# A change to a kernel

A Trainium2 kernel in raw Bass. Each change is traced through the code before it is run; then its result is given, and at the end why.

## The inputs

From the reference program:

~~~python
kernel_name = 'mk_decoder_postln_d1_seqx_r4_000eb5'
~~~

The reference program's inputs, by name, type and shape:

~~~text
x: float32 [1, 2048, 256]
ctx_1024: float32 [1, 1601, 256]
L0_attn_Wq: float32 [256, 512]
L0_attn_Wk: float32 [256, 512]
L0_attn_Wv: float32 [256, 512]
L0_attn_Wo: float32 [512, 256]
L0_attn_bo: float32 [256]
L0_xattn_Wq: float32 [256, 256]
L0_xattn_bq: float32 [256]
L0_xattn_Wk: float32 [256, 256]
L0_xattn_bk: float32 [256]
L0_xattn_Wv: float32 [256, 256]
L0_xattn_bv: float32 [256]
L0_xattn_Wo: float32 [256, 256]
L0_xattn_bo: float32 [256]
L0_ffn_gate_w: float32 [16, 256]
L0_ffn_w1: float32 [16, 128, 256]
L0_ffn_w3: float32 [16, 128, 256]
L0_ffn_w2: float32 [16, 256, 128]
L0_ffn_sw1: float32 [128, 256]
L0_ffn_sw3: float32 [128, 256]
L0_ffn_sw2: float32 [256, 128]
~~~

## The kernel

This version passes the check below. Parts that the changes do not touch are left out, as marked.

~~~python
from contextlib import ExitStack
import concourse.bass as bass
from concourse import mybir
F32 = mybir.dt.float32
BF16 = mybir.dt.bfloat16
ALU = mybir.AluOpType
ACT = mybir.ActivationFunctionType
X = mybir.AxisListType.X
P = 128
SEQ, DIM = 2048, 256
KEYS = 1601
TILES = SEQ // P
CHUNK = 512
CHUNKS = SEQ // CHUNK
TPC = CHUNK // P
DK = DIM // P
S_HEADS, S_DH = 8, 64
S_HID = S_HEADS * S_DH
SF = S_HID // P
S_SCALE = S_DH ** -0.5
C_HEADS, C_DH = 16, 16
C_SCALE = C_DH ** -0.5
GROUP = 4
GROUPS = C_HEADS // GROUP
KT = -(-KEYS // P)
LASTK = KEYS - (KT - 1) * P
VW = P // GROUP
SPLIT = 6
LEVELS = 3
SROWS = SPLIT * C_DH
Q_LEVEL = (0, 0, 0, 1, 1, 2)
K_LEVEL = (0, 1, 2, 0, 1, 0)
PIECES = 4
PW = -(-KEYS // PIECES)
UNITS = TPC * GROUP * PIECES
LEAD = KT + 3
EXPERTS, HID, TOPK = 16, 128, 4
FFN = EXPERTS + 1
EPS = 1e-5
def krows(kt):
    return P if kt < KT - 1 else LASTK
def piece(n):
    at = 0 if n == 0 else PW + (n - 1) * (PW - 1)
    return at, PW if n == 0 else PW - 1
assert sum(piece(n)[1] for n in range(PIECES)) == KEYS and LASTK > 0
def decoder_layer(nc, a, out):
    with ExitStack() as ctx:
        def sb(name, shape, dt=F32):
            return ctx.enter_context(nc.sbuf_tensor(name, shape, dt))
        def sem(name):
            return ctx.enter_context(nc.semaphore(name))
        kparts_d = nc.dram_tensor("kparts_d", (LEVELS, DIM, KEYS), BF16).ap()
        qparts_d = nc.dram_tensor("qparts_d", (LEVELS, DIM, SEQ), BF16).ap()
        psum = ctx.enter_context(nc.psum_tensor("psum", [P, 8 * CHUNK], F32))
        def bank(n, w=1):
            return psum[:, n * CHUNK:(n + w) * CHUNK]
        x_sb = sb("x_sb", [P, TILES, DIM])
        xT = sb("xT", [P, DK, SEQ])
# ... lines 59 to 63 left out
        ident = sb("ident", [P, P])
# ... lines 65 to 67 left out
        meanvar = sb("meanvar", [P, TPC, 2])
        var_eps = sb("var_eps", [P, TPC])
        rstd = sb("rstd", [P, TPC])
        bq_c = sb("bq_c", [P, DK])
        bk_c = sb("bk_c", [P, DK])
        small = sb("small", [P, 64])
        mpart = sb("mpart", [P, TPC * GROUP, PIECES])
        negmax = sb("negmax", [P, TPC * GROUP])
        nres = sb("nres", [P, TPC * GROUP])
        mlev = sb("mlev", [P, TPC, LEVELS, GROUP], BF16)
        maxT = sb("maxT", [LEVELS * GROUP, 2, CHUNK], BF16)
        region1 = sb("region1", [P, C_HEADS * (KEYS + 1) // 2 + KT * C_HEADS * VW])
        ekT = region1[:, 0:SF * SEQ].rearrange("p (f n) -> p f n", f=SF)
        v_s = region1[:, SF * SEQ:2 * SF * SEQ].rearrange("p (t n) -> p t n", t=TILES)
        KW = C_HEADS * KEYS // 2
        kstack = region1[:, 0:KW].bitcast(BF16).rearrange("p (h n) -> p h n", h=C_HEADS)
        vals = region1[:, KW:KW + KT * C_HEADS * VW].rearrange("p (t h w) -> p t h w", t=KT, h=C_HEADS)
        region2 = sb("region2", [P, 4 * CHUNK // 2 * GROUP + 3 * GROUP * CHUNK])
        def r2(at, n):
            return region2[:, at:at + n]
# ... lines 88 to 94 left out
        qnorm = r2(1024, 2 * S_HID).rearrange("p (b n) -> p b n", b=2)
        qsT = r2(2048, 2 * S_HID).rearrange("p (b n) -> p b n", b=2)
# ... lines 97 to 109 left out
        def r3(at, n, **k):
            return region3[:, at:at + n]
        wq_s, wk_s, wv_s = (r3(1024 * n, 1024).rearrange("p (k n) -> p k n", k=DK) for n in range(3))
        wo_s = r3(3072, 1024).rearrange("p (f n) -> p f n", f=SF)
        fold = r3(4096, 1024).rearrange("p (f n) -> p f n", f=SF)
        ctxT = r3(5120, DK * KEYS).rearrange("p (k n) -> p k n", k=DK)
        wq_c, wk_c, wv_c = (r3(5120 + DK * KEYS + 512 * n, 512).rearrange("p (k n) -> p k n", k=DK)
                            for n in range(3))
# ... lines 118 to 120 left out
        bv_row = sb("bv_row", [P, DIM])
# ... lines 122 to 126 left out
        GW = TILES * EXPERTS
        def gate_tile(n):
            return region1[:, n * GW:(n + 1) * GW].rearrange("p (t e) -> p t e", t=TILES)
# ... lines 130 to 134 left out
        def sems(*names):
            return [sem(n) for n in names]
        ld_xT, ld_wk, ld_wv, ld_wq, ld_wo, ld_x, ld_ctx, ld_cw, ld_bias, ld_woc = sems(
            "ld_xT", "ld_wk", "ld_wv", "ld_wq", "ld_wo", "ld_x", "ld_ctx", "ld_cw", "ld_bias", "ld_woc")
# ... lines 139 to 142 left out
        kc_ready, kc_copied, k_split, k_written, k_stacked, vc_ready, vc_copied = sems(
            "kc_ready", "kc_copied", "k_split", "k_written", "k_stacked", "vc_ready", "vc_copied")
# ... lines 145 to 165 left out
        block = ctx.enter_context(nc.Block())
        def units_until(step):
            return min(CHUNKS * GROUPS * UNITS, -(-UNITS * (step + 1 + LEAD) // KT))
        STEPS = CHUNKS * GROUPS * KT
        @block.sync
        def _(sp):
            sp.dma_start(xT[:, :, :], a["xT"].rearrange("(k p) n -> p k n", p=P)).then_inc(ld_xT, 16)
            sp.dma_start(wv_s, a["L0_attn_Wv"].rearrange("(k p) n -> p k n", p=P)).then_inc(ld_wv, 16)
            sp.dma_start(ctxT, a["ctxT"].rearrange("(k p) n -> p k n", p=P)).then_inc(ld_ctx, 16)
            sp.dma_start(wq_s, a["L0_attn_Wq"].rearrange("(k p) n -> p k n", p=P)).then_inc(ld_wq, 16)
            for w, name in ((wq_c, "L0_xattn_Wq"), (wk_c, "L0_xattn_Wk"), (wv_c, "L0_xattn_Wv")):
                sp.dma_start(w, a[name].rearrange("(k p) n -> p k n", p=P)).then_inc(ld_cw, 16)
            sp.dma_start(wo_c[:, :, :], a["L0_xattn_Wo"].rearrange("(k p) n -> p k n", p=P)).then_inc(ld_woc, 16)
            sp.wait_ge(k_split, 1)
            for k in range(LEVELS):
                sp.dma_start(kparts_d[k].rearrange("(f p) n -> p f n", p=P), kpart[:, k]).then_inc(k_written, 16)
            sp.wait_ge(k_written, 16 * LEVELS)
            for b in range(SPLIT):
                sp.dma_start(kstack[C_DH * b:C_DH * b + C_DH, :, :],
                             kparts_d[K_LEVEL[b]].rearrange("(h d) n -> d h n", d=C_DH)).then_inc(k_stacked, 16)
            for c in range(CHUNKS):
                sp.wait_ge(q_split, c + 1)
                sp.dma_start(qparts_d[:, :, c * CHUNK:(c + 1) * CHUNK].rearrange("k (f p) n -> p (k f) n", p=P),
                             qpart.rearrange("p k (f n) -> p (k f) n", f=DK)).then_inc(q_written, 16)
            sp.wait_ge(qp_ready, CHUNKS)
            for w, name, shared in ((w1T, "w1T", "sw1T"), (w3T, "w3T", "sw3T")):
                for k in range(DK):
                    sp.dma_start(w[:, k, 0:EXPERTS, :], a[name][k * P:(k + 1) * P]).then_inc(ld_w1, 16)
                    sp.dma_start(w[:, k, EXPERTS, :], a[shared][k * P:(k + 1) * P, :]).then_inc(ld_w1, 16)
            def stack_queries(G):
                c, g = divmod(G, GROUPS)
                if G == 0:
                    sp.wait_ge(q_written, 16 * CHUNKS)
                if G >= 4:
                    sp.wait_ge(st_ready, 2 * KT * (G - 3))
                for b in range(SPLIT):
                    sp.dma_start(
                        qstack[C_DH * b:C_DH * b + C_DH, g, :, :],
                        qparts_d[Q_LEVEL[b], g * GROUP * C_DH:(g + 1) * GROUP * C_DH,
                                 c * CHUNK:(c + 1) * CHUNK].rearrange("(h d) n -> d h n", d=C_DH)
                    ).then_inc(q_stacked[g], 16)
            def stack_max(G):
                sp.wait_ge(maxT_copied, G + 1)
                for k in range(LEVELS):
                    sp.dma_start(qstack[SROWS + k:SROWS + k + 1, G % GROUPS, :, :],
                                 maxT[GROUP * k:GROUP * k + GROUP, G % 2, :]).then_inc(max_stacked, 16)
            n = CHUNKS * GROUPS
            for G in range(n + 2):
                if G < n:
                    stack_queries(G)
                if G >= 2:
                    stack_max(G - 2)
            sp.wait_ge(pv_done, STEPS)
            sp.wait_ge(st_ready, 2 * STEPS)
            sp.dma_start(w2T[:, 0:EXPERTS, :], a["w2T"]).then_inc(ld_w2, 16)
            sp.dma_start(w2T[:, EXPERTS, :], a["sw2T"]).then_inc(ld_w2, 16)
            for t in range(TILES):
                sp.wait_ge(out_ready, t + 1)
                sp.dma_start(out[t * P:(t + 1) * P, :], x_sb[:, t, :]).then_inc(out_written, 16)
            sp.wait_ge(out_written, 16 * TILES)
        @block.gpsimd
        def _(pool):
            n = [0]
            def link(ins):
                n[0] += 1
                ins.then_inc(pool_step, 1)
                pool.wait_ge(pool_step, n[0])
            pool.memset(context, 0.0).then_inc(zeros_ready, 1)
            link(pool.memset(ident[:, :], 0.0))
            link(pool.memset(half_neg[:, :], -0.5))
            link(pool.affine_select(out=ident[:, :], in_=ident[:, :], compare_op=ALU.not_equal, fill=1.0,
                                    base=0, pattern=[[-1, P]], channel_multiplier=1))
            pool.tensor_copy(ident_b[:, :], ident[:, :]).then_inc(consts_ready, 1)
            pool.wait_ge(ld_x, 16)
            pool.wait_ge(ld_bias, 16 * 7)
            for t in range(TILES):
                pool.tensor_tensor(x_sb[:, t, :], x_sb[:, t, :], bo_row[:, :], ALU.add).then_inc(x_biased, 1)
            pool.wait_ge(ctx_ready, 1)
            link(pool.memset(vals, 0.0))
            pool.memset(vals[:, :, :, C_DH:C_DH + 1], 1.0).then_inc(zeros_ready, 1)
            pool.wait_ge(zeros_ready, 2)
            pool.memset(kstack[SROWS:SROWS + LEVELS, :, :], 1.0).then_inc(zeros_ready, 1)
            for var, done, count, w in ((b_var, b_rstd, TILES, 1), (c_var, c_rstd, CHUNKS, TPC),
                                        (d_var, d_rstd, CHUNKS, TPC)):
                for t in range(count):
                    if var is c_var and t == 0:
                        for n_t in range(TILES):
                            pool.wait_ge(x1T_ready, n_t + 1)
                            pool.tensor_tensor(x_sb[:, n_t, :], x_sb[:, n_t, :], boc_row[:, :],
                                               ALU.add).then_inc(x1_biased, 1)
                    if var is c_var and t == CHUNKS - 1:
                        pool.wait_ge(pv_done, STEPS)
                        link(pool.memset(zero_gate, 0.0))
                        link(pool.memset(expert_sel, 0.0))
                        pool.affine_select(out=expert_sel, in_=expert_sel, compare_op=ALU.not_equal, fill=1.0,
                                           base=0, pattern=[[-1, EXPERTS], [0, P]],
                                           channel_multiplier=1).then_inc(sel_ready, 1)
                    pool.wait_ge(var, t + 1)
                    at = t % TPC if w == 1 else 0
                    pool.tensor_tensor(rstd[:, at:at + w], var_eps[:, at:at + w], half_neg[:, 0:w],
                                       ALU.pow).then_inc(done, 1)
        @block.scalar
        def _(act):
            act.dma_start(wk_s, a["L0_attn_Wk"].rearrange("(k p) n -> p k n", p=P)).then_inc(ld_wk, 16)
            act.dma_start(x_sb[:, :, :], a["x"].rearrange("(t p) n -> p t n", p=P)).then_inc(ld_x, 16)
            act.dma_start(wo_s, a["L0_attn_Wo"].rearrange("(f p) n -> p f n", p=P)).then_inc(ld_wo, 16)
            act.dma_start(bo_row[:, :], a["L0_attn_bo"].rearrange("(a n) -> a n", a=1).broadcast_to([P, DIM])).then_inc(ld_bias, 16)
            act.dma_start(bv_row[:, :], a["L0_xattn_bv"].rearrange("(a n) -> a n", a=1).broadcast_to([P, DIM])).then_inc(ld_bias, 16)
            act.dma_start(boc_row[:, :], a["L0_xattn_bo"].rearrange("(a n) -> a n", a=1).broadcast_to([P, DIM])).then_inc(ld_bias, 16)
            act.dma_start(bq_c[:, :], a["bq2"]).then_inc(ld_bias, 16)
            act.dma_start(bk_c[:, :], a["bk2"]).then_inc(ld_bias, 16)
            for k in range(DK):
                act.dma_start(gate_wT[:, k, :], a["gateT"][k * P:(k + 1) * P, :]).then_inc(ld_bias, 16)
            for f in range(SF):
                act.wait_ge(kmax_ready, f + 1)
                act.activation(ekT[:, f, :], bank(4 * (f % 2), 4), ACT.Exp, bias=nkmax[:, f:f + 1],
                               accum_out=ksum[:, f:f + 1]).then_inc(k_exp, 1)
            for t in range(TILES):
                act.wait_ge(ekT_ready, t + 1)
                act.activation(ek[:, t, :], bank(4 + t % 2), ACT.Copy).then_inc(ek_copied, 1)
            act.wait_ge(ld_bias, 16 * 7)
            for f in range(DK):
                act.wait_ge(kc_ready, f + 1)
                act.activation(kf[:, f, :], psum[:, 4 * f * CHUNK:4 * f * CHUNK + KEYS], ACT.Identity,
                               bias=bk_c[:, f:f + 1]).then_inc(kc_copied, 1)
            for i in range(TILES + 12):
                if i < TILES:
                    act.wait_ge(q_centred, i + 1)
                    act.activation(qexp[:, i % 2, :], qexp[:, i % 2, :], ACT.Exp).then_inc(q_exp, 1)
                t = i - 1
                if 0 <= t < TILES:
                    act.wait_ge(qT_ready, t + 1)
                    if t >= 2:
                        act.wait_ge(y_ready, t - 1)
                    act.activation(qsT[:, t % 2, :], bank(2 + t % 2), ACT.Copy).then_inc(qT_copied, 1)
                t = i - 5
                if 0 <= t < TILES:
                    act.wait_ge(x1T_ready, t + 1)
                    act.activation(xT[:, :, t * P:(t + 1) * P],
                                   bank(5)[:, 0:DK * P].rearrange("p (k n) -> p k n", k=DK),
                                   ACT.Copy).then_inc(x1T_copied, 1)
                if (i - 10) % TPC == 0 and 0 <= (i - 10) // TPC < CHUNKS:
                    c = (i - 10) // TPC
                    act.wait_ge(qp_ready, c + 1)
                    if c >= 1:
                        act.wait_ge(q_split, c)
                    for f in range(DK):
                        act.activation(qf[:, f * CHUNK:(f + 1) * CHUNK], bank(6 + f), ACT.Identity,
                                       bias=bq_c[:, f:f + 1]).then_inc(qf_copied, 1)
            def copy_max(G):
                act.wait_ge(maxT_ready, G + 1)
                if G >= 2:
                    act.wait_ge(max_stacked, 16 * LEVELS * (G - 1))
                act.activation(maxT[:, G % 2, :], bank(5).bitcast(BF16)[0:LEVELS * GROUP, 0:CHUNK],
                               ACT.Copy).then_inc(maxT_copied, 1)
            def copy_num(G):
                act.wait_ge(pv_done, KT * (G + 1))
                if G >= 1:
                    act.wait_ge(den_ready, G)
                act.activation(numT[:, :], bank(4), ACT.Copy).then_inc(num_copied, 1)
            def copy_attnT(c, k):
                act.wait_ge(attnT_ready, DK * c + k + 1)
                if c >= 1:
                    act.wait_ge(co_ready, 2 * c)
                act.activation(attnT[:, k, :], bank(5), ACT.Copy).then_inc(attnT_copied, 1)
            def copy_x2T(c, k):
                act.wait_ge(x2T_ready, DK * c + k + 1)
                act.activation(xT[:, k, c * CHUNK:(c + 1) * CHUNK], bank(5), ACT.Copy).then_inc(x2T_copied, 1)
            copy_max(0)
            for G in range(CHUNKS * GROUPS):
# ... lines 336 to 376 left out
        def _(pe):
# ... lines 378 to 426 left out
                    pe.wait_ge(ctx_copied, 2)
                    pe.wait_ge(ld_wo, 16)
                    for j in range(SF):
                        mm = pe.matmul(bank(4 + j // 2)[:, (j % 2) * DIM:(j % 2 + 1) * DIM], context[:, j, :],
                                       wo_s[:, j, :], start=True, stop=True)
                    mm.then_inc(fold_ready, 1)
            pe.wait_ge(kc_copied, 1)
            for t in range(KT):
                r = krows(t)
                if t >= 4:
                    pe.wait_ge(vc_copied, t - 3)
                for k in range(DK):
                    mm = pe.matmul(bank(t % 4)[0:r, 0:DIM], ctxT[:, k, t * P:t * P + r], wv_c[:, k, :],
                                   start=(k == 0), stop=(k == DK - 1))
                mm.then_inc(vc_ready, 1)
            pe.wait_ge(ld_wq, 16)
            pe.wait_ge(kc_copied, 2)
            pe.wait_ge(vc_copied, KT)
            for i in range(TILES + 12):
                if i < TILES:
                    if i >= 2:
                        pe.wait_ge(q_centred, i - 1)
                    for k in range(DK):
                        mm = pe.matmul(bank(i % 2), xT[:, k, i * P:(i + 1) * P], wq_s[:, k, :],
                                       start=(k == 0), stop=(k == DK - 1))
                    mm.then_inc(q_ready, 1)
                t = i - 1
                if 0 <= t < TILES:
                    pe.wait_ge(qn_ready, t + 1)
                    if t >= 2:
                        pe.wait_ge(qT_copied, t - 1)
                    for f in range(SF):
                        mm = pe.transpose(bank(2 + t % 2)[:, f * P:(f + 1) * P],
                                          qnorm[:, t % 2, f * P:(f + 1) * P], ident[:, :])
                    mm.then_inc(qT_ready, 1)
                t = i - 2
                if 0 <= t < TILES:
                    pe.wait_ge(qT_copied, t + 1)
                    if t >= 1:
                        pe.wait_ge(y_read, t)
                    for f in range(SF):
                        mm = pe.matmul(bank(4)[:, 0:DIM], qsT[:, t % 2, f * P:(f + 1) * P], fold[:, f, :],
                                       start=(f == 0), stop=(f == SF - 1))
                    mm.then_inc(y_ready, 1)
                t = i - 5
                if 0 <= t < TILES:
                    pe.wait_ge(x1_ready, t + 1)
                    if t >= 1:
                        pe.wait_ge(x1T_copied, t)
                    for k in range(DK):
                        mm = pe.transpose(bank(5)[:, k * P:(k + 1) * P], x_sb[:, t, k * P:(k + 1) * P], ident[:, :])
                    mm.then_inc(x1T_ready, 1)
                if (i - 9) % TPC == 0 and 0 <= (i - 9) // TPC < CHUNKS:
                    c = (i - 9) // TPC
                    pe.wait_ge(x1T_copied, TPC * (c + 1))
                    if c >= 1:
                        pe.wait_ge(qf_copied, DK * c)
                    for f in range(DK):
                        for k in range(DK):
                            mm = pe.matmul(bank(6 + f), wq_c[:, k, f * P:(f + 1) * P],
                                           xT[:, k, c * CHUNK:(c + 1) * CHUNK], start=(k == 0), stop=(k == DK - 1))
                    mm.then_inc(qp_ready, 1)
            def max_unit(u):
                G, v = divmod(u, UNITS)
                qt, rest = divmod(v, GROUP * PIECES)
                j, n = divmod(rest, PIECES)
                g = G % GROUPS
                at, w = piece(n)
                if v == 0:
                    pe.wait_ge(q_stacked[g], 16 * SPLIT * (G // GROUPS + 1))
                if u >= 2:
                    pe.wait_ge(max_read, u - 1)
                pe.matmul(bank(6 + u % 2)[:, 0:w], qstack[0:SROWS, g, j, qt * P:(qt + 1) * P],
                          kstack[0:SROWS, g * GROUP + j, at:at + w], start=True, stop=True).then_inc(max_scores, 1)
            def turn_max(G):
                pe.wait_ge(max_split, G + 1)
                if G >= 1:
                    pe.wait_ge(maxT_copied, G)
                for t in range(TPC):
                    mm = pe.transpose(bank(5).bitcast(BF16)[0:LEVELS * GROUP, t * P:(t + 1) * P],
                                      mlev[:, t, :, :].rearrange("p k h -> p (k h)"), ident_b[:, :])
                mm.then_inc(maxT_ready, 1)
            def scores(s, pr):
                G, kt = divmod(s, KT)
                g, r = G % GROUPS, krows(kt)
                if kt == 0 and pr == 0:
                    pe.wait_ge(max_stacked, 16 * LEVELS * (G + 1))
                if s >= 1:
                    pe.wait_ge(p_ready, 2 * s + pr - 1)
                for j in (2 * pr, 2 * pr + 1):
                    mm = pe.matmul(bank(j)[0:r], kstack[0:SROWS + LEVELS, g * GROUP + j, kt * P:kt * P + r],
                                   qstack[0:SROWS + LEVELS, g, j, :], start=True, stop=True)
                mm.then_inc(st_ready, 1)
            def weigh(s):
                G, kt = divmod(s, KT)
                g, r = G % GROUPS, krows(kt)
                pe.wait_ge(p_ready, 2 * s + 2)
                if kt == 0 and G >= 1:
                    pe.wait_ge(num_copied, G)
                for j in range(GROUP):
                    mm = pe.matmul(bank(4)[VW * j:VW * (j + 1)], vals[0:r, kt, g * GROUP + j, :],
                                   prob[0:r, s % 3, j, :], start=(kt == 0), stop=(kt == KT - 1))
                mm.then_inc(pv_done, 1)
            def turn_num(G):
                pe.wait_ge(num_copied, G + 1)
                if G + 1 < CHUNKS * GROUPS:
                    pe.wait_ge(maxT_copied, G + 2)
                else:
                    pe.wait_ge(attn_ready, G)
                for t in range(TPC):
                    mm = pe.transpose(bank(5)[:, t * P:(t + 1) * P], numT[:, t * P:(t + 1) * P], ident[:, :])
                mm.then_inc(den_ready, 1)
            def turn_attn(c, k):
                pe.wait_ge(attn_ready, GROUPS * (c + 1))
                if k >= 1:
                    pe.wait_ge(attnT_copied, DK * c + k)
                for t in range(TPC):
                    mm = pe.transpose(bank(5)[:, t * P:(t + 1) * P],
                                      attn[:, t, 2 * k:2 * k + 2, :, :].rearrange("p g h d -> p (g h d)"), ident[:, :])
                mm.then_inc(attnT_ready, 1)
# ... lines 547 to 559 left out
            def turn_x2(c, k):
                pe.wait_ge(x2_ready, TPC * (c + 1))
                if k == 0 and c + 1 < CHUNKS:
                    pe.wait_ge(attn_ready, GROUPS * (c + 1) + 1)
                if k >= 1:
                    pe.wait_ge(x2T_copied, DK * c + k)
                for t in range(TPC):
                    mm = pe.transpose(bank(5)[:, t * P:(t + 1) * P],
                                      x_sb[:, TPC * c + t, k * P:(k + 1) * P], ident[:, :])
                mm.then_inc(x2T_ready, 1)
            pe.wait_ge(qf_copied, DK * CHUNKS)
            pe.wait_ge(k_stacked, 16 * SPLIT)
            pe.wait_ge(zeros_ready, 3)
            for u in range(units_until(-1)):
                max_unit(u)
            turn_max(0)
            for s in range(STEPS):
                G, kt = divmod(s, KT)
# ... lines 578 to 614 left out
            pe.wait_ge(x2T_copied, DK * CHUNKS)
            pe.wait_ge(ld_bias, 16 * 7)
            for t in range(TILES):
                for k in range(DK):
# ... lines 619 to 629 left out
            def hidden(i):
# ... lines 631 to 638 left out
                if e < EXPERTS:
                    if i >= 1:
                        pe.wait_ge(gated, EXPERTS * c + e)
                    pe.matmul(bank(4), expert_sel[:, e, :], cT[:, c * CHUNK:(c + 1) * CHUNK],
                              start=True, stop=True).then_inc(cb_ready, 1)
            def second(i):
                c, e = divmod(i, FFN)
                if e < EXPERTS:
                    pe.wait_ge(gated, EXPERTS * c + e + 1)
                else:
                    pe.wait_ge(h_read, i + 1)
                if e == 0 and c >= 1:
                    pe.wait_ge(ffn_copied, DK * c)
                for d in range(DK):
                    mm = pe.matmul(bank(6 + d), w2T[:, e, d * P:(d + 1) * P], act_h[:, i % 2, :],
                                   start=(e == 0), stop=(e == FFN - 1))
                mm.then_inc(act_done, 1)
            def turn_ffn(c, half):
                n = 2 * c + half
                pe.wait_ge(ffn_copied, DK * (c + 1))
                if n >= 1:
                    pe.wait_ge(ffnN_read, n)
                for q in range(2):
                    t = 2 * half + q
                    for d in range(DK):
                        mm = pe.transpose(bank(5)[:, q * DIM + d * P:q * DIM + (d + 1) * P],
                                          ffnT[:, d, t * P:(t + 1) * P], ident[:, :])
                mm.then_inc(ffnN_ready, 1)
# ... lines 667 to 677 left out
        def _(dve):
            n = [0]
            def link(ins):
                n[0] += 1
                ins.then_inc(vec_step, 1)
                dve.wait_ge(vec_step, n[0])
            for f in range(SF):
                dve.wait_ge(kT_ready, f + 1)
                dve.tensor_reduce(nkmax[:, f:f + 1], bank(4 * (f % 2), 4), X, ALU.max, negate=True).then_inc(kmax_ready, 1)
            for t in range(TILES):
                dve.wait_ge(v_ready, t + 1)
                dve.tensor_copy(v_s[:, t, :], bank(t % 4)).then_inc(v_copied, 1)
            dve.wait_ge(k_exp, SF)
            link(dve.reciprocal(krec[:, :], ksum[:, :]))
            dve.wait_ge(ctx_ready, 1)
            dve.wait_ge(zeros_ready, 1)
            for half in (0, S_DH):
                dve.tensor_copy(context[half:half + S_DH, :, half:half + S_DH],
# ... lines 696 to 698 left out
            for j in range(SF):
                ins = dve.tensor_scalar(fold[:, j, :], bank(4 + j // 2)[:, (j % 2) * DIM:(j % 2 + 1) * DIM],
                                        krec[:, j:j + 1], S_SCALE, ALU.mult, ALU.mult)
            ins.then_inc(fold_copied, 1)
            for f in range(DK):
                dve.wait_ge(kc_copied, f + 1)
                link(dve.tensor_scalar(kf[:, f, :], kf[:, f, :], C_SCALE, None, ALU.mult))
                link(dve.tensor_copy(kpart[:, 0, f, :], kf[:, f, :]))
                link(dve.tensor_tensor(kres, kf[:, f, :], kpart[:, 0, f, :], ALU.subtract))
                link(dve.tensor_copy(kpart[:, 1, f, :], kres))
                link(dve.tensor_tensor(kres, kres, kpart[:, 1, f, :], ALU.subtract))
                ins = dve.tensor_copy(kpart[:, 2, f, :], kres)
                if f == DK - 1:
                    ins.then_inc(k_split, 1)
                else:
                    link(ins)
            dve.wait_ge(zeros_ready, 3)
            dve.wait_ge(ld_bias, 16 * 7)
            for t in range(KT):
                r = krows(t)
                dve.wait_ge(vc_ready, t + 1)
                dve.tensor_tensor(vals[0:r, t, :, 0:C_DH],
                                  bank(t % 4)[0:r, 0:DIM].rearrange("p (h d) -> p h d", h=C_HEADS),
                                  bv_row[0:r, :].rearrange("p (h d) -> p h d", h=C_HEADS),
                                  ALU.add).then_inc(vc_copied, 1)
            dve.wait_ge(k_written, 16 * LEVELS)
            def norm_stats(r, at, last, signal):
                link(dve.bn_stats(stats[:, at, :], r))
                link(dve.bn_aggr(meanvar[:, at, :], stats[:, at, :]))
            qmax = [small[:, 32 * b:32 * b + S_HEADS] for b in range(2)]
            qsum = [small[:, 32 * b + 8:32 * b + 8 + S_HEADS] for b in range(2)]
            qrec = [small[:, 32 * b + 16:32 * b + 16 + S_HEADS] for b in range(2)]
            def heads(ap):
                return ap.rearrange("p (h d) -> p h d", h=S_HEADS)
            def spread(ap):
                return ap.rearrange("p (h o) -> p h o", o=1).broadcast_to([P, S_HEADS, S_DH])
            for i in range(TILES + 12):
                if i < TILES:
                    dve.wait_ge(q_ready, i + 1)
                    if i >= 2:
                        dve.wait_ge(q_centred, i - 1)
                        dve.wait_ge(qn_ready, i - 1)
                    link(dve.tensor_reduce(qmax[i % 2], heads(bank(i % 2)), X, ALU.max))
                    dve.tensor_tensor(heads(qexp[:, i % 2, :]), heads(bank(i % 2)), spread(qmax[i % 2]),
                                      ALU.subtract).then_inc(q_centred, 1)
                t = i - 1
                if 0 <= t < TILES:
                    dve.wait_ge(q_exp, t + 1)
                    link(dve.tensor_reduce(qsum[t % 2], heads(qexp[:, t % 2, :]), X, ALU.add))
                    link(dve.reciprocal(qrec[t % 2], qsum[t % 2]))
                    if t >= 2:
                        dve.wait_ge(qT_ready, t - 1)
                    dve.tensor_tensor(heads(qnorm[:, t % 2, :]), heads(qexp[:, t % 2, :]), spread(qrec[t % 2]),
                                      ALU.mult).then_inc(qn_ready, 1)
                t = i - 3
                if 0 <= t < TILES:
                    dve.wait_ge(y_ready, t + 1)
                    dve.wait_ge(x_biased, t + 1)
                    if t >= 2:
                        dve.wait_ge(x1_ready, t - 1)
                    dve.tensor_tensor(resid[:, t % 2, :], bank(4)[:, 0:DIM], x_sb[:, t, :], ALU.add).then_inc(y_read, 1)
                    dve.wait_ge(y_read, t + 1)
                    norm_stats(resid[:, t % 2, :], t % TPC, None, None)
                    dve.tensor_scalar(var_eps[:, t % TPC:t % TPC + 1], meanvar[:, t % TPC, 1:2], EPS, None,
                                      ALU.add).then_inc(b_var, 1)
                t = i - 4
                if 0 <= t < TILES:
                    dve.wait_ge(b_rstd, t + 1)
                    dve.tensor_scalar(x_sb[:, t, :], resid[:, t % 2, :], meanvar[:, t % TPC, 0:1],
                                      rstd[:, t % TPC:t % TPC + 1], ALU.subtract, ALU.mult).then_inc(x1_ready, 1)
                if (i - 11) % TPC == 0 and 0 <= (i - 11) // TPC < CHUNKS:
                    c = (i - 11) // TPC
                    dve.wait_ge(qf_copied, DK * (c + 1))
                    if c >= 1:
                        dve.wait_ge(q_written, 16 * c)
                    link(dve.tensor_copy(qpart[:, 0, :], qf))
                    link(dve.tensor_tensor(qres, qf, qpart[:, 0, :], ALU.subtract))
                    link(dve.tensor_copy(qpart[:, 1, :], qres))
                    link(dve.tensor_tensor(qres, qres, qpart[:, 1, :], ALU.subtract))
                    dve.tensor_copy(qpart[:, 2, :], qres).then_inc(q_split, 1)
            def read_max(u):
                w = piece(u % PIECES)[1]
                dve.wait_ge(max_scores, u + 1)
                v = u % UNITS
                dve.tensor_reduce(mpart[:, v // PIECES, v % PIECES:v % PIECES + 1], bank(6 + u % 2)[:, 0:w], X,
                                  ALU.max).then_inc(max_read, 1)
            def split_max(G):
                lev = [mlev[:, :, k, :] for k in range(LEVELS)]
                neg = negmax[:, :].rearrange("p (t h) -> p t h", t=TPC)
                res = nres[:, :].rearrange("p (t h) -> p t h", t=TPC)
                dve.wait_ge(max_read, UNITS * (G + 1))
                link(dve.tensor_reduce(negmax[:, :], mpart[:, :, :], X, ALU.max, negate=True))
                if G >= 1:
                    dve.wait_ge(maxT_ready, G)
                link(dve.tensor_copy(lev[0], neg))
                link(dve.tensor_tensor(res, neg, lev[0], ALU.subtract))
                link(dve.tensor_copy(lev[1], res))
                link(dve.tensor_tensor(res, res, lev[1], ALU.subtract))
                dve.tensor_copy(lev[2], res).then_inc(max_split, 1)
            def divide(G):
                dve.wait_ge(den_ready, G + 1)
                num = bank(5).rearrange("p (t h w) -> p t h w", t=TPC, h=GROUP)
                link(dve.reciprocal(den_rec[:, :, :, :], num[:, :, :, C_DH:C_DH + 1]))
                if G >= GROUPS:
                    dve.wait_ge(attnT_ready, DK * (G // GROUPS))
                dve.tensor_tensor(attn[:, :, G % GROUPS, :, :], num[:, :, :, 0:C_DH],
                                  den_rec[:, :, :, :].broadcast_to([P, TPC, GROUP, C_DH]),
                                  ALU.mult).then_inc(attn_ready, 1)
            def add_residual(c, half, ready, read):
                k = 2 * c + half
                dve.wait_ge(ready, k + 1)
                at = TPC * c + 2 * half
                dve.tensor_tensor(x_sb[:, at:at + 2, :], bank(5).rearrange("p (t n) -> p t n", t=2),
                                  x_sb[:, at:at + 2, :], ALU.add).then_inc(read, 1)
                dve.wait_ge(read, k + 1)
                for q in range(2):
                    norm_stats(x_sb[:, at + q, :], 2 * half + q, None, None)
            def normalise(c, rsig, done):
                dve.wait_ge(rsig, c + 1)
                for t in range(TPC):
                    dve.tensor_scalar(x_sb[:, TPC * c + t, :], x_sb[:, TPC * c + t, :], meanvar[:, t, 0:1],
                                      rstd[:, t:t + 1], ALU.subtract, ALU.mult).then_inc(done, 1)
            def add_eps(sig):
                dve.tensor_scalar(var_eps[:, :], meanvar[:, :, 1], EPS, None, ALU.add).then_inc(sig, 1)
            def reads(lo, hi):
                for u in range(lo, hi):
                    read_max(u)
                    if u % UNITS == UNITS - 1:
                        split_max(u // UNITS)
            dve.wait_ge(x1_biased, TILES)
            reads(0, units_until(-1))
            for s in range(STEPS):
                G, kt = divmod(s, KT)
                c, g = divmod(G, GROUPS)
                reads(units_until(s - 1), units_until(s))
# ... lines 834 to 847 left out
            def flat(ap):
                return ap.rearrange("p t e -> p (t e)")
            def wide(ap):
                return ap.rearrange("p (t o) -> p t o", o=1).broadcast_to([P, TILES, EXPERTS])
# ... lines 852 to 856 left out
            link(dve.tensor_reduce(one, logit, X, ALU.max))
            dve.tensor_tensor(work, logit, wide(one), ALU.subtract).then_inc(gate_centred, 1)
            dve.wait_ge(gate_exp, 1)
            link(dve.tensor_reduce(one, work, X, ALU.add))
# ... lines 861 to 910 left out
    def arr(x):
        return np.ascontiguousarray(x)
# ... lines 913 to 925 left out
def kernel(**inputs):
# ... lines 927 to 932 left out
    aps = {k: nc.dram_tensor(f"in_{k}", v.shape, mybir.dt.from_np(v.dtype), kind="ExternalInput").ap()
           for k, v in given.items()}
    out = nc.dram_tensor("out_dram", (SEQ, DIM), F32, kind="ExternalOutput").ap()
# ... lines 936 to 939 left out
~~~

## The check

Each version is built for the chip and then run in the instruction-level simulator with its race detector on. The run must end, and the outputs must be finite and agree with the reference within bounds. A version can fail by a data race, a semaphore race, a deadlock, NaN or inf, wrong values, a read of memory that it has not written, or a refusal by the build. The simulator fills memory that was never written with NaN and refuses most reads of bytes that still belong to an earlier tile.

## Change 1, to the kernel above

~~~diff
--- before.py
+++ after.py
@@ -33,7 +33,8 @@
 PIECES = 4
 PW = -(-KEYS // PIECES)
 UNITS = TPC * GROUP * PIECES
-LEAD = KT + 3
+SPLIT_STEPS = 6
+LEAD = KT + 4
 EXPERTS, HID, TOPK = 16, 128, 4
 FFN = EXPERTS + 1
 EPS = 1e-5
@@ -71,7 +72,7 @@
         bq_c = sb("bq_c", [P, DK])
         bk_c = sb("bk_c", [P, DK])
         small = sb("small", [P, 64])
-        mpart = sb("mpart", [P, TPC * GROUP, PIECES])
+        mpart = sb("mpart", [P, 2, TPC * GROUP, PIECES])
         negmax = sb("negmax", [P, TPC * GROUP])
         nres = sb("nres", [P, TPC * GROUP])
         mlev = sb("mlev", [P, TPC, LEVELS, GROUP], BF16)
@@ -188,6 +189,7 @@
                 sp.dma_start(qparts_d[:, :, c * CHUNK:(c + 1) * CHUNK].rearrange("k (f p) n -> p (k f) n", p=P),
                              qpart.rearrange("p k (f n) -> p (k f) n", f=DK)).then_inc(q_written, 16)
             sp.wait_ge(qp_ready, CHUNKS)
+            sp.wait_ge(vc_ready, KT)
             for w, name, shared in ((w1T, "w1T", "sw1T"), (w3T, "w3T", "sw3T")):
                 for k in range(DK):
                     sp.dma_start(w[:, k, 0:EXPERTS, :], a[name][k * P:(k + 1) * P]).then_inc(ld_w1, 16)
@@ -288,24 +290,24 @@
                 act.wait_ge(kc_ready, f + 1)
                 act.activation(kf[:, f, :], psum[:, 4 * f * CHUNK:4 * f * CHUNK + KEYS], ACT.Identity,
                                bias=bk_c[:, f:f + 1]).then_inc(kc_copied, 1)
-            for i in range(TILES + 12):
+            for i in range(TILES + 13):
                 if i < TILES:
                     act.wait_ge(q_centred, i + 1)
                     act.activation(qexp[:, i % 2, :], qexp[:, i % 2, :], ACT.Exp).then_inc(q_exp, 1)
-                t = i - 1
+                t = i - 2
                 if 0 <= t < TILES:
                     act.wait_ge(qT_ready, t + 1)
                     if t >= 2:
                         act.wait_ge(y_ready, t - 1)
                     act.activation(qsT[:, t % 2, :], bank(2 + t % 2), ACT.Copy).then_inc(qT_copied, 1)
-                t = i - 5
+                t = i - 6
                 if 0 <= t < TILES:
                     act.wait_ge(x1T_ready, t + 1)
                     act.activation(xT[:, :, t * P:(t + 1) * P],
                                    bank(5)[:, 0:DK * P].rearrange("p (k n) -> p k n", k=DK),
                                    ACT.Copy).then_inc(x1T_copied, 1)
-                if (i - 10) % TPC == 0 and 0 <= (i - 10) // TPC < CHUNKS:
-                    c = (i - 10) // TPC
+                if (i - 11) % TPC == 0 and 0 <= (i - 11) // TPC < CHUNKS:
+                    c = (i - 11) // TPC
                     act.wait_ge(qp_ready, c + 1)
                     if c >= 1:
                         act.wait_ge(q_split, c)
@@ -430,7 +432,54 @@
                         mm = pe.matmul(bank(4 + j // 2)[:, (j % 2) * DIM:(j % 2 + 1) * DIM], context[:, j, :],
                                        wo_s[:, j, :], start=True, stop=True)
                     mm.then_inc(fold_ready, 1)
-            pe.wait_ge(kc_copied, 1)
+            pe.wait_ge(ld_wq, 16)
+            pe.wait_ge(kc_copied, 2)
+            for i in range(TILES + 13):
+                if i < TILES:
+                    if i >= 2:
+                        pe.wait_ge(q_centred, i - 1)
+                    for k in range(DK):
+                        mm = pe.matmul(bank(i % 2), xT[:, k, i * P:(i + 1) * P], wq_s[:, k, :],
+                                       start=(k == 0), stop=(k == DK - 1))
+                    mm.then_inc(q_ready, 1)
+                t = i - 2
+                if 0 <= t < TILES:
+                    pe.wait_ge(qn_ready, t + 1)
+                    if t >= 2:
+                        pe.wait_ge(qT_copied, t - 1)
+                    for f in range(SF):
+                        mm = pe.transpose(bank(2 + t % 2)[:, f * P:(f + 1) * P],
+                                          qnorm[:, t % 2, f * P:(f + 1) * P], ident[:, :])
+                    mm.then_inc(qT_ready, 1)
+                t = i - 3
+                if 0 <= t < TILES:
+                    pe.wait_ge(qT_copied, t + 1)
+                    if t >= 1:
+                        pe.wait_ge(y_read, t)
+                    for f in range(SF):
+                        mm = pe.matmul(bank(4)[:, 0:DIM], qsT[:, t % 2, f * P:(f + 1) * P], fold[:, f, :],
+                                       start=(f == 0), stop=(f == SF - 1))
+                    mm.then_inc(y_ready, 1)
+                t = i - 6
+                if 0 <= t < TILES:
+                    pe.wait_ge(x1_ready, t + 1)
+                    if t >= 1:
+                        pe.wait_ge(x1T_copied, t)
+                    for k in range(DK):
+                        mm = pe.transpose(bank(5)[:, k * P:(k + 1) * P], x_sb[:, t, k * P:(k + 1) * P], ident[:, :])
+                    mm.then_inc(x1T_ready, 1)
+                if (i - 10) % TPC == 0 and 0 <= (i - 10) // TPC < CHUNKS:
+                    c = (i - 10) // TPC
+                    pe.wait_ge(x1T_copied, TPC * (c + 1))
+                    if c >= 1:
+                        pe.wait_ge(qf_copied, DK * c)
+                    for f in range(DK):
+                        for k in range(DK):
+                            mm = pe.matmul(bank(6 + f), wq_c[:, k, f * P:(f + 1) * P],
+                                           xT[:, k, c * CHUNK:(c + 1) * CHUNK], start=(k == 0), stop=(k == DK - 1))
+                    mm.then_inc(qp_ready, 1)
+            pe.wait_ge(q_centred, TILES)
+            pe.wait_ge(qT_copied, TILES)
             for t in range(KT):
                 r = krows(t)
                 if t >= 4:
@@ -439,53 +488,6 @@
                     mm = pe.matmul(bank(t % 4)[0:r, 0:DIM], ctxT[:, k, t * P:t * P + r], wv_c[:, k, :],
                                    start=(k == 0), stop=(k == DK - 1))
                 mm.then_inc(vc_ready, 1)
-            pe.wait_ge(ld_wq, 16)
-            pe.wait_ge(kc_copied, 2)
-            pe.wait_ge(vc_copied, KT)
-            for i in range(TILES + 12):
-                if i < TILES:
-                    if i >= 2:
-                        pe.wait_ge(q_centred, i - 1)
-                    for k in range(DK):
-                        mm = pe.matmul(bank(i % 2), xT[:, k, i * P:(i + 1) * P], wq_s[:, k, :],
-                                       start=(k == 0), stop=(k == DK - 1))
-                    mm.then_inc(q_ready, 1)
-                t = i - 1
-                if 0 <= t < TILES:
-                    pe.wait_ge(qn_ready, t + 1)
-                    if t >= 2:
-                        pe.wait_ge(qT_copied, t - 1)
-                    for f in range(SF):
-                        mm = pe.transpose(bank(2 + t % 2)[:, f * P:(f + 1) * P],
-                                          qnorm[:, t % 2, f * P:(f + 1) * P], ident[:, :])
-                    mm.then_inc(qT_ready, 1)
-                t = i - 2
-                if 0 <= t < TILES:
-                    pe.wait_ge(qT_copied, t + 1)
-                    if t >= 1:
-                        pe.wait_ge(y_read, t)
-                    for f in range(SF):
-                        mm = pe.matmul(bank(4)[:, 0:DIM], qsT[:, t % 2, f * P:(f + 1) * P], fold[:, f, :],
-                                       start=(f == 0), stop=(f == SF - 1))
-                    mm.then_inc(y_ready, 1)
-                t = i - 5
-                if 0 <= t < TILES:
-                    pe.wait_ge(x1_ready, t + 1)
-                    if t >= 1:
-                        pe.wait_ge(x1T_copied, t)
-                    for k in range(DK):
-                        mm = pe.transpose(bank(5)[:, k * P:(k + 1) * P], x_sb[:, t, k * P:(k + 1) * P], ident[:, :])
-                    mm.then_inc(x1T_ready, 1)
-                if (i - 9) % TPC == 0 and 0 <= (i - 9) // TPC < CHUNKS:
-                    c = (i - 9) // TPC
-                    pe.wait_ge(x1T_copied, TPC * (c + 1))
-                    if c >= 1:
-                        pe.wait_ge(qf_copied, DK * c)
-                    for f in range(DK):
-                        for k in range(DK):
-                            mm = pe.matmul(bank(6 + f), wq_c[:, k, f * P:(f + 1) * P],
-                                           xT[:, k, c * CHUNK:(c + 1) * CHUNK], start=(k == 0), stop=(k == DK - 1))
-                    mm.then_inc(qp_ready, 1)
             def max_unit(u):
                 G, v = divmod(u, UNITS)
                 qt, rest = divmod(v, GROUP * PIECES)
@@ -568,6 +570,7 @@
                                       x_sb[:, TPC * c + t, k * P:(k + 1) * P], ident[:, :])
                 mm.then_inc(x2T_ready, 1)
             pe.wait_ge(qf_copied, DK * CHUNKS)
+            pe.wait_ge(vc_copied, KT)
             pe.wait_ge(k_stacked, 16 * SPLIT)
             pe.wait_ge(zeros_ready, 3)
             for u in range(units_until(-1)):
@@ -712,15 +715,6 @@
                     ins.then_inc(k_split, 1)
                 else:
                     link(ins)
-            dve.wait_ge(zeros_ready, 3)
-            dve.wait_ge(ld_bias, 16 * 7)
-            for t in range(KT):
-                r = krows(t)
-                dve.wait_ge(vc_ready, t + 1)
-                dve.tensor_tensor(vals[0:r, t, :, 0:C_DH],
-                                  bank(t % 4)[0:r, 0:DIM].rearrange("p (h d) -> p h d", h=C_HEADS),
-                                  bv_row[0:r, :].rearrange("p (h d) -> p h d", h=C_HEADS),
-                                  ALU.add).then_inc(vc_copied, 1)
             dve.wait_ge(k_written, 16 * LEVELS)
             def norm_stats(r, at, last, signal):
                 link(dve.bn_stats(stats[:, at, :], r))
@@ -732,7 +726,7 @@
                 return ap.rearrange("p (h d) -> p h d", h=S_HEADS)
             def spread(ap):
                 return ap.rearrange("p (h o) -> p h o", o=1).broadcast_to([P, S_HEADS, S_DH])
-            for i in range(TILES + 12):
+            for i in range(TILES + 13):
                 if i < TILES:
                     dve.wait_ge(q_ready, i + 1)
                     if i >= 2:
@@ -750,7 +744,7 @@
                         dve.wait_ge(qT_ready, t - 1)
                     dve.tensor_tensor(heads(qnorm[:, t % 2, :]), heads(qexp[:, t % 2, :]), spread(qrec[t % 2]),
                                       ALU.mult).then_inc(qn_ready, 1)
-                t = i - 3
+                t = i - 4
                 if 0 <= t < TILES:
                     dve.wait_ge(y_ready, t + 1)
                     dve.wait_ge(x_biased, t + 1)
@@ -761,13 +755,13 @@
                     norm_stats(resid[:, t % 2, :], t % TPC, None, None)
                     dve.tensor_scalar(var_eps[:, t % TPC:t % TPC + 1], meanvar[:, t % TPC, 1:2], EPS, None,
                                       ALU.add).then_inc(b_var, 1)
-                t = i - 4
+                t = i - 5
                 if 0 <= t < TILES:
                     dve.wait_ge(b_rstd, t + 1)
                     dve.tensor_scalar(x_sb[:, t, :], resid[:, t % 2, :], meanvar[:, t % TPC, 0:1],
                                       rstd[:, t % TPC:t % TPC + 1], ALU.subtract, ALU.mult).then_inc(x1_ready, 1)
-                if (i - 11) % TPC == 0 and 0 <= (i - 11) // TPC < CHUNKS:
-                    c = (i - 11) // TPC
+                if (i - 12) % TPC == 0 and 0 <= (i - 12) // TPC < CHUNKS:
+                    c = (i - 12) // TPC
                     dve.wait_ge(qf_copied, DK * (c + 1))
                     if c >= 1:
                         dve.wait_ge(q_written, 16 * c)
@@ -776,25 +770,42 @@
                     link(dve.tensor_copy(qpart[:, 1, :], qres))
                     link(dve.tensor_tensor(qres, qres, qpart[:, 1, :], ALU.subtract))
                     dve.tensor_copy(qpart[:, 2, :], qres).then_inc(q_split, 1)
+            dve.wait_ge(zeros_ready, 3)
+            dve.wait_ge(ld_bias, 16 * 7)
+            for t in range(KT):
+                r = krows(t)
+                dve.wait_ge(vc_ready, t + 1)
+                dve.tensor_tensor(vals[0:r, t, :, 0:C_DH],
+                                  bank(t % 4)[0:r, 0:DIM].rearrange("p (h d) -> p h d", h=C_HEADS),
+                                  bv_row[0:r, :].rearrange("p (h d) -> p h d", h=C_HEADS),
+                                  ALU.add).then_inc(vc_copied, 1)
             def read_max(u):
                 w = piece(u % PIECES)[1]
                 dve.wait_ge(max_scores, u + 1)
                 v = u % UNITS
-                dve.tensor_reduce(mpart[:, v // PIECES, v % PIECES:v % PIECES + 1], bank(6 + u % 2)[:, 0:w], X,
+                dve.tensor_reduce(mpart[:, u // UNITS % 2, v // PIECES, v % PIECES:v % PIECES + 1], bank(6 + u % 2)[:, 0:w], X,
                                   ALU.max).then_inc(max_read, 1)
-            def split_max(G):
+            def split_max(G, n):
                 lev = [mlev[:, :, k, :] for k in range(LEVELS)]
                 neg = negmax[:, :].rearrange("p (t h) -> p t h", t=TPC)
                 res = nres[:, :].rearrange("p (t h) -> p t h", t=TPC)
-                dve.wait_ge(max_read, UNITS * (G + 1))
-                link(dve.tensor_reduce(negmax[:, :], mpart[:, :, :], X, ALU.max, negate=True))
-                if G >= 1:
-                    dve.wait_ge(maxT_ready, G)
-                link(dve.tensor_copy(lev[0], neg))
-                link(dve.tensor_tensor(res, neg, lev[0], ALU.subtract))
-                link(dve.tensor_copy(lev[1], res))
-                link(dve.tensor_tensor(res, res, lev[1], ALU.subtract))
-                dve.tensor_copy(lev[2], res).then_inc(max_split, 1)
+                if n == 0:
+                    dve.wait_ge(max_read, UNITS * (G + 1))
+                    ins = dve.tensor_reduce(negmax[:, :], mpart[:, G % 2, :, :], X, ALU.max, negate=True)
+                elif n == 1:
+                    if G >= 1:
+                        dve.wait_ge(maxT_ready, G)
+                    ins = dve.tensor_copy(lev[0], neg)
+                elif n == 2:
+                    ins = dve.tensor_tensor(res, neg, lev[0], ALU.subtract)
+                elif n == 3:
+                    ins = dve.tensor_copy(lev[1], res)
+                elif n == 4:
+                    ins = dve.tensor_tensor(res, res, lev[1], ALU.subtract)
+                else:
+                    dve.tensor_copy(lev[2], res).then_inc(max_split, 1)
+                if n < SPLIT_STEPS - 1:
+                    link(ins)
             def divide(G):
                 dve.wait_ge(den_ready, G + 1)
                 num = bank(5).rearrange("p (t h w) -> p t h w", t=TPC, h=GROUP)
@@ -823,8 +834,11 @@
             def reads(lo, hi):
                 for u in range(lo, hi):
                     read_max(u)
-                    if u % UNITS == UNITS - 1:
-                        split_max(u // UNITS)
+                    if u >= UNITS and u % UNITS < SPLIT_STEPS:
+                        split_max(u // UNITS - 1, u % UNITS)
+                    if u == CHUNKS * GROUPS * UNITS - 1:
+                        for step in range(SPLIT_STEPS):
+                            split_max(u // UNITS, step)
             dve.wait_ge(x1_biased, TILES)
             reads(0, units_until(-1))
             for s in range(STEPS):
~~~

### Trace

1. The hunks in order.
- Constants: `SPLIT_STEPS = 6`, `LEAD` 16 to 17 (KT = 13).
- `mpart` gains a slot axis of 2 (256 more bytes per partition).
- SP: `vc_ready >= KT` before the `w1T`/`w3T` loads.
- ACT loop: 29 trips, offsets 1→2, 5→6, 10→11.
- PE: the self-attention loop moves ahead of the V projection, offsets 2, 3, 6, 10. `vc_copied >= KT` leaves its front, and `q_centred`, `qT_copied >= 16` guard the V loop (banks 0-3).
- PE: `vc_copied >= KT` before `max_unit`.
- DVE: the `vals` loop moves behind the main loop, together with `zeros_ready >= 3` and `ld_bias`. Offsets become 4, 5, 12.
- DVE: `read_max` uses slot `u // UNITS % 2`, and `split_max` is spread over reads 0..5 of the next group.

2. Waits lost in front of the PE loop. The old loop stood behind `vc_copied >= 13`. DVE raised that after `fold_copied`, `k_split` and `zeros_ready >= 3`. The printed part of the old PE text shows no direct wait on `fold_copied` before reading `fold[:, f, :]`.
- Is `fold` now read early? The y matmul waits `qT_copied` ← `qT_ready` ← `qn_ready`. `qn_ready` comes from a DVE instruction behind the linked `kf` chain and `k_written`. Each `link` waits for completion of a later DVE instruction than the `fold` writes, and the Trainium skill, PSUM — Partial Sum Buffer, gives the VectorE queue as strict FIFO with engine-attached increments firing on completion. The same chain puts the y write to bank 4 after DVE's reads of banks 4 and 5 for `fold`.
- Is the first write early? `q` matmuls for i = 0, 1 write banks 0 and 1 with only `ld_wq` and `kc_copied >= 2`. ACT reads `psum[:, 0:1601]` (banks 0-3) for f = 0 and banks 4-7 for f = 1, and both are complete at count 2. The old V loop wrote bank 0 after `kc_copied >= 1` alone and bank 1 next, so earlier readers of banks 0 and 1 were ordered by that point. DVE's context read precedes `ctx_copied >= 2`, which PE has passed.
- Banks 2 and 3 (`qT`) wait on `qn_ready`, and banks 5-7 wait on `x1_ready` and `x1T_copied`, all later than `kc_copied`.

3. Waits lost in front of the DVE loop: `zeros_ready >= 3` and `ld_bias`. The loop touches, among others, `qexp`, `qnorm`, `resid`, `x_sb`, `small`, `qpart`. Pool's memsets behind `zeros_ready` write `vals` and `kstack`, both in `region1`. `qnorm` and `qsT` are in `region2`. The placement of `qexp`, `resid`, `qpart`, `kf` is left out. `dve.wait_ge(k_written, 48)` stays in front of the loop, and `x_biased` still guards `x_sb`. The `vals` writes keep both waits.

4. The retimed loop, checked for cycles. Producer trips for tile t: `q_ready` PE t, `q_centred` DVE t, `q_exp` ACT t, `qn_ready` DVE t+1, `qT_ready` PE t+2, `qT_copied` ACT t+2, `y_ready` PE t+3, `y_read`/`b_var` DVE t+4, `x1_ready` DVE t+5, `x1T_ready` PE t+6, `x1T_copied` ACT t+6.
- PE trip i: `q_centred >= i-1` (DVE trip i-2), `qn_ready` of i-2 (DVE i-1), `y_read >= t` with t = i-3, which is tile i-4 (DVE trip i), `x1_ready` of i-6 (DVE i-1).
- Can DVE trip i reach `y_read` of tile i-4? It needs `q_ready` i (start of PE trip i), `q_exp` of i-1, `qT_ready >= i-2` (tile i-3, PE trip i-1) and `y_ready` of i-4 (PE trip i-1). None lies behind PE's wait.
- ACT trip i: `qT_ready` of i-2 comes early in PE trip i. `y_ready >= t-1` is tile i-4, PE trip i-1. `x1T_ready` of i-6 comes at the end of PE trip i, which needs nothing from ACT beyond trip i-1 and earlier trip-i work.
- Chunk c: PE at 4c+10 needs tile 4c+3 copied (ACT trip 4c+9), ACT follows at 4c+11, DVE at 4c+12. For c = 3 that is 22, 23, 24, inside 29 trips. ACT's `q_split >= c` comes from DVE trip 4c+8.
- `qexp` slot: the write at trip i waits `qn_ready >= i-1`. `resid` slot waits `x1_ready >= t-1`. The write of `xT` tile i-6 follows the q matmul of that tile through the whole chain.
All offsets from the `qT` transpose on moved together and no cycle appears.

5. Moved V projection. Banks 0 and 1 are last read by the `q_centred` subtract, banks 2 and 3 by `qT_copied`, and both are awaited at 16. Inside the loop `vc_copied >= t-3` protects `bank(t % 4)`. DVE's `vals` loop sits after its trip 28 and needs only `vc_ready`. `scores` writes banks 0-3 behind the new `vc_copied >= 13`, which also orders `vals` before `weigh`.
- Are `ctxT` and `wv_c` still intact? They lie in `region3` from 5120. `w1T`/`w3T` placement is left out. Their loads now wait `vc_ready >= 13`, raised by the last V matmul. `w2T` loads at the end. SP's `stack_queries` follows that wait, and PE raises `vc_ready` without needing SP.

6. The max pipeline. UNITS = 64, total 1024. `units_until(-1)` = ceil(64·17/13) = 84. PE runs units 0..83, then `turn_max(0)` waits `max_split >= 1`. DVE reads 0..83 and splits group 0 at u = 64..69. PE's unit u waits `max_read >= u-1`, so both advance. `q_stacked[1]` for u = 64 has no dependence on `maxT_copied`: SP issues `stack_max(0)` only after `stack_queries(2)`.
- Group G's split ends at u = 64(G+1)+5. `units_until(s)` exceeds that when s+18 > 13(G+1)+1.02, so s ≥ 13G-3. Before, the split came when s+17 ≥ 13(G+1), at s = 13G-4. The split is one step later, at kt = 10 of group G-1 instead of 9.
- Where PE calls `turn_max(G)` is left out (lines 578 to 614), as are the ACT and DVE step bodies. A call placed before PE issues units 64(G+1)+5 would wait for ever. The diff does not touch those lines. G = 1: `units_until(9)` = ceil(64·27/13) = 133, so units up to 132; unit 133 comes at s = 10. The call must therefore sit in step 10 or later, after unit 133.

7. `q_stacked` with the larger lead. Unit 64G is issued when s+18 > 13G, so s = 13G-17. SP's `stack_queries(G)` waits `st_ready >= 26(G-3)`, scores through step 13G-40, long before. It also follows `stack_max(G-3)`, needing `maxT_copied >= G-2`, from about step 13G-42. Closed.

8. `mpart` slots. Group G+1 writes the other slot while step n = 0 reads slot G % 2 at u = 64(G+1), behind `max_read >= 64(G+1)`, and is linked. Group G+2 rewrites that slot 64 reads later. `negmax` and `nres` steps are linked. The next group's n = 0 write of `negmax` and n = 2 write of `res` follow the unlinked `lev[2]` copy with a `max_read` wait or a link between. `mlev` waits `maxT_ready >= G`. At the end, group 14 splits at u = 960..965 and group 15 at u = 1023, with `max_read >= 1024` and `maxT_ready >= 15`. u = 1023 is read at s = 190, while split 14 finished at s = 179. The old code waited for the same count at s = 191. `max_split` reaches 16. The local `n` in `split_max` shadows the list only there, and `link` closes over the outer one.

9. Weighing. No fault follows from the printed lines. The riskiest new accesses are the late reads of `ctxT`/`wv_c`, closed by `sp.wait_ge(vc_ready, KT)`, and the V writes to banks 0-3, closed by the two waits at 16. The open points lie in omitted lines: a hang if `turn_max` is called before step 10's units, then an alias race. The forecast is a pass.

Verdict before the run: it passes the check (chance of passing: 66 in 100).

### Result

The version failed with a data race.

~~~text
RaceCondition: Serialization hazard (Pool instruction with Q7 core 0 writing SBUF partitions 96-111 then Pool instruction with Q7 core 6 writing SBUF partitions 96-111): the earlier instruction is Pool instruction #29 and engine Pool is only synchronized with Pool instructions through #28 when the current instruction issues; two Q7 cores both reading, or both writing, the same 16 SBUF partitions at the same time can corrupt data and hang the Pool engine (seen on trn2 hardware). Make the Pool engine wait for the earlier instruction's completion before it issues the current one.
Earlier instruction:
I-334 :  PL Memset wait:S[zeros_ready]>=2 out=[dt.bfloat16@region1_set+3738624:[[38944, 3], [1, 25616]]] mode=Const constant=16256  update:S[zeros_ready]++1
Current instruction:
I-336 :  PL TensorTensor wait:S[b_var]>=1 out=[dt.float32@rstd_set:[[4, 128], [1, 1]]] in=[dt.float32@var_eps_set:[[4, 128], [1, 1]], dt.float32@half_neg_set:[[4, 128], [1, 1]]] op=AluOpType.pow  update:S[b_rstd]++1
~~~

## Trying a fix

The message names two Pool instructions. The earlier, I-334 (Pool #29), is the `kstack[SROWS:SROWS + LEVELS]` memset. It starts at partition SROWS = 96, so core 0 serves partitions 96-111. The current one, I-336, is the first `rstd` pow. It starts at partition 0, so core 6 serves 96-111. Pool is synchronized only through #28 and the pow waits only for `b_var >= 1`. Before the change DVE passed `zeros_ready >= 3` ahead of its main loop, so every `b_var` implied that the memset was complete. Change 1 moved that wait behind the loop with the `vals` code. A repair can make Pool wait for its own third `zeros_ready` increment. Placed right after the memset, it needs no other engine and leaves DVE's new order alone. No other printed Pool compute instruction visibly starts off partition 0.

~~~diff
--- before.py
+++ after.py
@@ -248,4 +248,5 @@
             pool.wait_ge(zeros_ready, 2)
             pool.memset(kstack[SROWS:SROWS + LEVELS, :, :], 1.0).then_inc(zeros_ready, 1)
+            pool.wait_ge(zeros_ready, 3)
             for var, done, count, w in ((b_var, b_rstd, TILES, 1), (c_var, c_rstd, CHUNKS, TPC),
                                         (d_var, d_rstd, CHUNKS, TPC)):
~~~

Pool's three memsets that raise `zeros_ready` are all issued before the new wait, so the count reaches 3 without any other engine and every `pow` starts after the 96-98 memset. No increment or byte is added. What remains is what the first fault may have hidden: the left-out calls of `turn_max` against the split that now ends one step later, and aliases of moved buffers in left-out lines. Neither shows a fault in the printed code, so a pass is more likely than not. Chance of passing: 85 in 100.

The patched version passed the check.

The run confirms that the added wait clears the hazard and that nothing behind it fails the check; the patched version was not run on a chip. The patch cures the fault with one wait in Pool's own stream. It keeps the whole change and gives up only the overlap of the `kstack` memset with the Pool instruction after it, which is the hazard itself. The printed Pool lines show no second place to mend.

## Why change 1 failed

The deciding rule comes from the message: two Q7 cores must not both read or both write the same 16 partitions at once, and it applies although the two outputs lie in different tensors. The Trainium skill, GPSIMD Engine Reference, agrees that consecutive Pool instructions are no barrier between cores. On trn2 such a meeting has been seen to corrupt data and hang the engine; whether it occurs depends on timing.

The trace in hindsight. Step 3 named the lost wait and closed it too early: "Pool's memsets behind `zeros_ready` write `vals` and `kstack`, both in `region1`." It asked only whether the DVE loop touches those bytes, and never followed what DVE signals back to Pool. No step checked the order inside the Pool block, where the `kstack` memset has neither `link` nor any other wait for its own completion before the first `pow`.

Step 9's "No fault follows from the printed lines" is therefore false. Step 5's "PE raises `vc_ready` without needing SP" is also too broad: PE's V loop waits on `vc_copied`, which DVE raises only after a loop that waits on `q_written >= 48` from SP. SP issues those DMAs before its new `vc_ready` wait, so no hang follows. The same step's statement that DVE's `vals` loop "needs only `vc_ready`" is also false: `dve.wait_ge(zeros_ready, 3)` and `dve.wait_ge(ld_bias, 16 * 7)` stand directly in front of that loop.

The counts of steps 4, 6, 7 and 8 hold on recount. The suspected `turn_max` hang and alias race did not appear in the simulator run of the patched version, which differs from the failing one only by one Pool line.

To carry over. When a wait on a Pool semaphore is moved or removed on another engine, follow the signals that engine sends back to Pool, and check that each unlinked Pool instruction is still known to be complete before a later Pool instruction in which a different Q7 core reads the 16 partitions it reads or writes the 16 partitions it writes, even when the two use different tensors. The cores are counted from each operand's start partition, so two instructions that start at the same partition do not meet in this way.
